# A change to a kernel

A Trainium2 kernel in raw Bass. Each change is traced through the code before it is run; then its result is given, and at the end why.

## The inputs

From the reference program:

~~~python
kernel_name = 'mk_xattn_seq_d1_seqx_r2_9a43aa'
~~~

The reference program's inputs, by name, type and shape:

~~~text
x: float32 [8, 512, 1024]
ctx_2048: float32 [8, 512, 1024]
mask_Bx1xSxS2_ff0: float32 [8, 1, 512, 512]
L0_xattn_Wq: float32 [1024, 1024]
L0_xattn_bq: float32 [1024]
L0_xattn_Wk: float32 [1024, 256]
L0_xattn_bk: float32 [256]
L0_xattn_Wv: float32 [1024, 256]
L0_xattn_bv: float32 [256]
L0_xattn_Wo: float32 [1024, 1024]
L0_xattn_bo: float32 [1024]
L0_xattn_gamma: float32 [1024]
L0_xattn_beta: float32 [1024]
~~~

## The kernel

This version passes the check below. Parts that the changes do not touch are left out, as marked.

~~~python
from contextlib import ExitStack
import concourse.bass as bass
from concourse import mybir
F32 = mybir.dt.float32
F32R = mybir.dt.float32r
ALU = mybir.AluOpType
ACT = mybir.ActivationFunctionType
P = 128
HIGHEST = 3.4028234e38
NG = 8
KD = 8
PV_PARTS = 1
BASE = {1: 256.32, 2: 463.56, 3: 671.62, 4: 879.00, 5: 1086.39, 6: 1293.78, 7: 1501.17}
PLACES = {
    "pro": {
        "x_load C": (0, 4),
        "x_turn C": (9.21, 9.85, 12.13, 13.42, 15.41, 16.34, 18.33, 20.91),
        "x_hi C": (9.97, 10.61, 12.89, 14.18, 16.17, 17.42, 19.09, 21.67),
        "x_lo C": (10.72, 12.01, 13.64, 14.93, 16.92, 19.5, 20.79, 22.42),
        "x_load X": (9.8, 15.6),
        "x_turn X": (22.64, 23.83, 25.27, 26.71, 29.87, 30.51, 32.18, 33.62),
        "x_hi X": (23.4, 24.65, 26.03, 27.47, 30.63, 31.88, 33.13, 34.38),
# ... lines 23 to 1011 left out
WINDOWS = {
# ... lines 1013 to 1019 left out
Y_TURN = {0: 2, 1: 2, 2: 3, 3: 3, 4: 3, 5: 4, 6: 4, 7: 5}
def kind_of(t, batches):
    return "pro" if t < 0 else "first" if t == 0 else "last" if t == batches - 1 else "mid"
def places_of(t, batches):
    return PLACES["second" if t == 1 else kind_of(t, batches)]
def tiles_in(t, batches):
    return [(x.rstrip("0123456789"), int(x[-1]), g) for g, xs in sorted(WINDOWS[kind_of(t, batches)].items())
            for x in xs.split()]
def depths(what, m):
    return {"h": range(4), "f": range(4, 6), "e": range(4, 8) if m < 4 else range(6, 8)}[what]
ROW_BLOCKS = ([("h", c, d) for c in range(2) for d in range(4)] + [("f", 1, 4), ("f", 1, 5)]
              + [("e", 0, 4), ("e", 0, 5), ("e", 0, 6), ("e", 1, 6), ("e", 0, 7), ("e", 1, 7)])
def steps(batches):
    entries = []
    for t in range(-1, batches):
        kind = kind_of(t, batches)
        at = places_of(t, batches)
        base = BASE[t] if kind in ("mid", "last") else 0.0
        def put(place, *entry):
            entries.append((base + place, len(entries), (t,) + entry))
        if t >= 0:
            for g in range(NG):
                put(at["stack"][g], "load_stack", g)
                for n in range(16):
                    for what in ("score", "max", "exp"):
                        put(at[what][g][n], what, g, n // 4, n % 4)
                for n in range(4):
                    put(at["turn"][g][n], "turn", g, n)
                    put(at["pv_out"][g][n], "pv_out", g, n)
                for n in range(PV_PARTS - 1):
                    put(at["pvp"][g][n], "pv", g, n)
                put(at["pv"][g], "pv", g, PV_PARTS - 1)
                for what in ("recip", "spread", "v_load", "sel", "rbc", "rbc_out", "norm"):
                    put(at[what][g], what, g)
                if kind != "last":
                    put(at["o_store"][g], "o_store", g)
            for st in range(4):
                put(at["mask"][st], "load_mask", st)
        for what in {"pro": "CX", "first": "CX", "mid": "OCX", "last": "OE"}[kind]:
# ... lines 1059 to 1068 left out
        for what, m, _ in tiles_in(t, batches):
# ... lines 1070 to 1091 left out
        for what in {"mid": "o", "last": "o"}.get(kind, ""):
# ... lines 1093 to 1113 left out
def attention_kernel(nc, x, ctx, mask, wq, bq, wk, bk, wv, bv, wo, bo, gamma, beta, out):
    B, L, D = x.shape
    S = ctx.shape[1]
    KV = wk.shape[1]
    HD = 32
    GH = D // KV
    LT = L // P
    NJ = S // 32
    SCALE = float(HD) ** -0.5
    EPS = 1e-6
    NB = B
    SLOTS = 11
    NW = 5
    assert (L, S, GH * HD, KV // HD, D // P) == (512, 512, P, NG, KD) and NB > 3
    STEPS = steps(NB)
    with ExitStack() as stack:
        def sb(name, shape, dt):
            return stack.enter_context(nc.sbuf_tensor(name, shape, dt))
        def sem(name):
            return stack.enter_context(nc.semaphore(name))
        def dram(name, shape, dt):
            return nc.dram_tensor(name, shape, dt, kind="Internal").ap()
# ... lines 1136 to 1140 left out
        o_d = dram("o_d", [NB * NG, P, L], F32)
        w_d = dram("w_d", [12, P, KD * P], F32)
        ident = sb("ident", [P, P], F32)
        pick = sb("pick", [P, HD], F32)
        bq_c = sb("bq_c", [P, NG], F32)
        bq_s = sb("bq_s", [P, NG], F32)
        bkv_c = sb("bkv_c", [P, 4], F32)
# ... lines 1148 to 1164 left out
        with nc.sbuf_tensor("w_raw", [P, NW, 2, KD // 2, P], F32) as w_raw:
# ... lines 1166 to 1170 left out
        x_t = sb("x_t", [P, 2, L], F32)
        part = sb("part", [P, 2, L], F32)
        part_hi = sb("part_hi", [P, 2, L], F32R)
        with nc.sbuf_tensor("first_c", [P, KD, 2, L], F32R) as first_c:
            pass
        turned_p = sb("turned_p", [P, NJ, GH, LT, 32], F32)
        probs = sb("probs", [P, 2, GH, S], F32)
        mask_l = sb("mask_l", [P, LT, S], F32)
        q_stack = [sb(f"q_stack{i}", [96, GH, L], F32R) for i in range(2)]
        k_stack = [sb(f"k_stack{i}", [96, S], F32R) for i in range(2)]
        v_all = sb("v_all", [P, 2, NJ * HD], F32)
        pv_sb = sb("pv_sb", [P, 4, L], F32)
        r_wide = sb("r_wide", [P, LT, GH, HD], F32)
        r_all = sb("r_all", [P, L], F32)
        o_sb = sb("o_sb", [P, L], F32)
        yT_sb = sb("yT_sb", [P, 2, L], F32)
        y_sb = sb("y_sb", [P, LT, D], F32)
        bank = [stack.enter_context(nc.psum_tensor(f"bank{i}", [P, 512], F32)) for i in range(8)]
        S_ps = bank[0:4]
        PV_ps = bank[4:8]
        C = bank[4:6]
        R_ps, Y_ps, O_ps = bank[6], bank[6], bank[7]
        consts_ready = sem("consts_ready")
        biases_in, bias_scaled = sem("biases_in"), sem("bias_scaled")
        relay_in = sem("relay_in")
# ... lines 1196 to 1200 left out
        x_turned, hi_done, lo_done = sem("x_turned"), sem("hi_done"), sem("lo_done")
        c_half = [sem("c_half0"), sem("c_half1")]
        c_full = [sem("c_full0"), sem("c_full1")]
        c_free = [sem("c_free0"), sem("c_free1")]
        part_hi_done, part_lo_done = sem("part_hi_done"), sem("part_lo_done")
        part_stored = [sem("part_stored0"), sem("part_stored1")]
        v_turned, v_in = sem("v_turned"), [sem("v_in0"), sem("v_in1")]
        mask_in = [sem(f"mask_in{i}") for i in range(4)]
        stack_in = [sem("stack_in0"), sem("stack_in1")]
        score_done, max_done, exp_done, turned = sem("score_done"), sem("max_done"), sem("exp_done"), sem("turned")
        pv_done, pv_out = sem("pv_done"), sem("pv_out")
        recip_done, spread_done = sem("recip_done"), sem("spread_done")
        rbc_done, rbc_out = sem("rbc_done"), sem("rbc_out")
        sel_done, normed, out_stored = sem("sel_done"), sem("normed"), sem("out_stored")
        rows_in, res_in = sem("rows_in"), sem("res_in")
        y_turned, y_added = sem("y_turned"), sem("y_added")
        y_stat, y_mv, y_std, y_rstd, y_mean = (sem(n) for n in ("y_stat", "y_mv", "y_std", "y_rstd", "y_mean"))
        w_used, bo_in, row_res = sem("w_used"), sem("bo_in"), sem("row_res")
        row_full, row_kept, row_biased, row_added = (sem(n) for n in ("row_full", "row_kept", "row_biased", "row_added"))
        end_added = sem("end_added")
        pv_out_v = sem("pv_out_v")
        row_mean_done, row_sq_done, row_std_done = sem("row_mean_done"), sem("row_sq_done"), sem("row_std_done")
        row_rstd_done, row_scaled = sem("row_rstd_done"), sem("row_scaled")
        z_cen, z_mul, z_done, z_stored = sem("z_cen"), sem("z_mul"), sem("z_done"), sem("z_stored")
        def wait(eng, s, n):
            if n > 0:
                eng.wait_ge(s, n)
        def direct(t, what):
            return t <= 0 or t == 1 and what == "q"
        TILE, HALF, WEIGHT, W_IN, PART, STORED, PASSED, NEW_IN_BANK = {}, {}, {}, {}, {}, {}, {}, set()
# ... lines 1231 to 1263 left out
        ROWS = [(e[2], e[3]) for e in STEPS if e[1] == "row" and e[4] == depths(e[2], e[3])[-1]]
        ROW = {x: n + 1 for n, x in enumerate(ROWS)}
        FULL = [x for x in ROWS if x[1] % 4 < 3]
        USES = [(e[2], e[3] // 4, e[4]) for e in STEPS if e[1] == "row" and e[3] % 4 == 3]
        KEPT = ROWS[:12]
# ... lines 1269 to 1271 left out
        WINDOW = {new[:3]: new[3] for new in NEW_IN_BANK}
        FIRST_TILES = [max(n for x, n in TILE.items() if x[0] == -1 and x[2] % 2 == c) for c in range(2)]
        BIASES_AT = [n for n, e in enumerate(STEPS) if e[1] == "w_load"][3] + 1
        CHUNKS = [(t, what, d) for t in range(-1, NB)
                  for what in {"pro": "CX", "first": "CX", "mid": "OCX", "last": "OE"}[kind_of(t, NB)]
                  for d in range(KD)]
        CHUNK = {x: n + 1 for n, x in enumerate(CHUNKS)}
        RING = CHUNKS[KD:]
        PLACE = {x: n for n, x in enumerate(RING)}
        THROUGH = [x for x in CHUNKS if x[1] != "E"]
        TURN = {x: n for n, x in enumerate(THROUGH)}
        def chunk_at(t, what, d):
            if (t, what) == (-1, "C"):
                return [first_c[:, d, i, :] for i in range(2)]
            n = PLACE[t, what, d] % SLOTS
            return [ring_hi[:, n, :], ring_lo[:, n, :]]
        def used_up(eng, t, what, d):
            n = PLACE.get((t, what, d), -1) - SLOTS
            if n >= 0:
                u, old, i = RING[n]
                last = {"C": (u, "kv", 3), "X": (u + 1, "q", 7), "O": (u, "o", 7)}[old]
                half_used(eng, last + (i // 4,))
        def tiles_until(t, g, c):
            return max(PASSED.get((u, w, c), 0) for u in range(t + 1) for w in range(NG) if (u, w) <= (t, g)) or FIRST_TILES[c]
        def half_used(eng, x):
            if x[1] == "b":
                eng.wait_ge(w_used, x[2] + 1)
                return
            eng.wait_ge((c_half, c_full)[x[3]][x[2] % 2], HALF[x])
        def x_no(t, what, d):
            return 16 * (t + 1) + {"C": 0, "X": 8}[what] + d + 1
        def v_no(t, m):
            return 2 * (t + 1) + m - 1
        def group(t, g):
            return NG * t + g
        def number(t, g, st, h):
            return 16 * group(t, g) + 4 * st + h
        def row_batch(t, what):
            return t if what == "e" else t - 1
        def source(t, what):
            return {"kv": (t, "C"), "Q": (t, "X"), "q": (t - 1, "X"), "o": (t, "O")}[what]
        def weight_id(what, m):
            return {"kv": 0, "q": 4, "Q": 4}[what] + m
        def queries_of(t, g):
            return (t, "q", g) if g >= 4 or t == 0 and g >= 1 else (t - 1, "Q", g)
        def y_before(t, g):
            return 0 if t == 0 else NG * (t - 1) + sum(1 for w in Y_TURN.values() if w <= g)
        def first_raw(what, half):
            return {("C", 0): probs[:, 0, :, :].rearrange("p h s -> p (h s)"),
                    ("C", 1): probs[:, 1, :, :].rearrange("p h s -> p (h s)"),
                    ("X", 0): pv_sb[:, :, :].rearrange("p r l -> p (r l)"),
                    ("X", 1): x_raw[:, :, :, :].rearrange("p b l f -> p (b l f)")}[what, half]\
                .rearrange("p (l f) -> p l f", f=128)
        def row_bank(what, m):
            return bank[m] if what == "e" else C[m % 2]
        LAST_ROWS = [x_raw[:, 0, :, :].rearrange("p l f -> p (l f)"), x_raw[:, 1, :, :].rearrange("p l f -> p (l f)"),
                     part[:, :, :].rearrange("p c l -> p (c l)"),
                     part_hi[:, :, :].bitcast(F32).rearrange("p c l -> p (c l)")]
        def row_made(eng, what, m):
            if m % 4 == 3:
                eng.wait_ge(w_used, USES.index((what, m // 4, depths(what, m)[-1])) + 1)
            else:
                eng.wait_ge(row_full, FULL.index((what, m)) + 1)
        def sums_bank(t, g):
            return S_ps[3] if (t, g) == (NB - 1, NG - 1) else R_ps
        block = stack.enter_context(nc.Block())
        @block.sync
        def _(sp):
            def load_x(t, what, p):
# ... lines 1341 to 1347 left out
                n = 8 * t + (4 if what == "X" else 0) + p
                sp.wait_ge(x_turned, 16 + max(0, 2 * (n - 1)))
                for r in range(4):
                    sp.dma_start(x_raw[32 * r:32 * (r + 1), p % 2, :, :],
                                 rows[:, :, 256 * r + 64 * p:256 * r + 64 * (p + 1)]).then_inc(x_in[p % 2], 16)
            def load_o(t, what, d):
                b = row_batch(t, what)
                n = TURN[t, what, d]
                sp.wait_ge(out_stored, 16 * (NG * b + d + 1))
                sp.wait_ge(lo_done, CHUNK[THROUGH[n - 2]])
                sp.dma_start(x_t[:, n % 2, :], o_d[NG * b + d]).then_inc(o_in[d % 2], 16)
            def load_mask(t, st):
                wait(sp, max_done, number(t - 1, NG - 1, st, 3) + 1)
                sp.dma_start(mask_l[:, st, :], mask[t, 0].rearrange("(a p) s -> p a s", p=P)[:, st, :])\
                  .then_inc(mask_in[st], 16)
            def rows_of(i):
                w, m = (wk, i) if i < 2 else (wv, i - 2) if i < 4 else (wq, i - 4)
                return [a[:, :, m * P:(m + 1) * P] for a in w.rearrange("(r k p) c -> r p k c", r=4, p=32)]
            def relay(i):
                to = w_d[i].rearrange("p (k c) -> p k c", k=KD)
                for r, rows in enumerate(rows_of(i)):
                    sp.dma_start(to[32 * r:32 * (r + 1), :, :], rows).then_inc(relay_in, 16)
# ... lines 1370 to 1393 left out
            def store_qk(t, what, m):
                sp.wait_ge(part_lo_done, PART[t, what, m])
                if what == "kv":
                    hi_dst, lo_dst, row = k_hi_d, k_lo_d, 2 * (t + 1) + m
                else:
                    hi_dst, lo_dst, row = q_hi_d, q_lo_d, NG * (t if what == "q" else t + 1) + m
                sp.dma_start(hi_dst[row], part_hi[:, m % 2, :].bitcast(F32)).then_inc(part_stored[m % 2], 16)
                sp.dma_start(lo_dst[row], part[:, m % 2, :]).then_inc(part_stored[m % 2], 16)
            def store_v(t, m):
                sp.wait_ge(v_turned, v_no(t, m))
                sp.dma_start(v_d[2 * (t + 1) + m - 2], part_hi[:, m % 2, :].bitcast(F32))\
                  .then_inc(part_stored[m % 2], 16)
            def load_stack(t, g):
                G = group(t, g)
# ... lines 1408 to 1418 left out
            def load_v(t, g):
                wait(sp, pv_done, group(t, g) - 1)
                sp.wait_ge(part_stored[g // 4], STORED[t - 1, "kv", 2 + g // 4][0])
                for r in range(4):
                    sp.dma_start(v_all[32 * r:32 * (r + 1), g % 2, :],
                                 v_d[2 * t + g // 4][HD * (g % 4):HD * (g % 4 + 1), :]).then_inc(v_in[g % 2], 16)
            for n, (t, *e) in enumerate(STEPS):
# ... lines 1426 to 1454 left out
                elif kind == "o_store":
                    G = group(t, e[1])
                    sp.wait_ge(normed, G + 1)
                    sp.dma_start(o_d[G], o_sb[:, :]).then_inc(out_stored, 16)
                elif kind == "res_load":
                    what, lt = e[1:]
                    b = row_batch(t, what)
                    wait(sp, z_stored, 64 * b)
                    sp.dma_start(y_sb[:, lt, :], x[b, lt * P:(lt + 1) * P, :]).then_inc(res_in, 16)
                elif kind == "row_res":
                    lt = e[1]
                    if lt < 2:
                        sp.wait_ge(x_turned, 16 * NB)
                    else:
                        for c in range(2):
# ... lines 1470 to 1475 left out
                elif kind == "z_store":
                    b, lt = row_batch(t, e[1]), e[2]
                    sp.wait_ge(z_done, LT * b + lt + 1)
                    sp.dma_start(out[b, lt * P:(lt + 1) * P, :], y_sb[:, lt, :]).then_inc(z_stored, 16)
            sp.wait_ge(z_stored, 64 * NB)
        @block.gpsimd
        def _(pool):
            nc.gpsimd.memset(ident[:, :], 0.0).then_inc(consts_ready, 1)
            nc.gpsimd.memset(pick[:, :], 0.0).then_inc(consts_ready, 1)
            nc.gpsimd.memset(eps_c[:, :], EPS).then_inc(consts_ready, 1)
            pool.wait_ge(consts_ready, 3)
            nc.gpsimd.affine_select(out=ident[:, :], in_=ident[:, :], compare_op=ALU.not_equal, fill=1.0, base=0,
                                    pattern=[[-1, P]], channel_multiplier=1).then_inc(consts_ready, 1)
            for c in range(4):
                pool.wait_ge(consts_ready, 4 + c)
                nc.gpsimd.affine_select(out=pick[:, :], in_=pick[:, :], compare_op=ALU.not_equal, fill=1.0,
                                        base=-32 * c, pattern=[[-1, HD]], channel_multiplier=1)\
                  .then_inc(consts_ready, 1)
            for t, *e in STEPS:
                kind = e[0]
                if kind == "w_lo":
                    n = WEIGHT[t, e[1], e[2], e[3]]
                    pool.wait_ge(w_hi_done, n + 1)
                    nc.gpsimd.tensor_tensor(w_sb[:, n % NW, 1, :, :], w_raw[:, n % NW, 1, :, :],
                                            w_sb[:, n % NW, 0, :, :].bitcast(F32), ALU.subtract).then_inc(w_lo_done, 1)
                elif kind == "lo":
                    what, m = e[1:]
                    c = m % 2
                    pool.wait_ge(part_hi_done, PART[t, what, m])
                    nc.gpsimd.tensor_tensor(part[:, c, :], part[:, c, :], part_hi[:, c, :].bitcast(F32), ALU.subtract)\
                      .then_inc(part_lo_done, 1)
                elif kind == "x_lo" and not (t == -1 and e[1] == "X") and e[1:] != ["E", 7]:
                    x = (t, e[1], e[2])
                    hi, lo = chunk_at(*x)
                    pool.wait_ge(hi_done, CHUNK[x])
                    nc.gpsimd.tensor_tensor(lo, o_sb[:, :] if e[1] == "E" else x_t[:, TURN[x] % 2, :], hi.bitcast(F32),
                                            ALU.subtract).then_inc(lo_done, 1)
                elif kind == "spread":
                    G = group(t, e[1])
                    pool.wait_ge(recip_done, G + 1)
                    wait(pool, rbc_done, G)
                    nc.gpsimd.tensor_copy(r_wide[:, :, :, :].rearrange("p a h d -> p (a h) d"),
                                          r_sums[:, :].rearrange("p (a o) -> p a o", o=1).broadcast_to([P, 16, HD]))\
# ... lines 1519 to 1545 left out
        def _(act):
            for t, *e in STEPS:
# ... lines 1548 to 1554 left out
                elif kind == "x_hi":
                    what, d = e[1:]
                    x = (t, what, d)
                    if what in "CX":
                        act.wait_ge(x_turned, x_no(*x))
                    elif what == "O":
                        act.wait_ge(o_in[d % 2], 16 * (4 * row_batch(t, what) + d // 2 + 1))
                    else:
                        act.wait_ge(normed, group(t, d) + 1)
                    used_up(act, *x)
                    nc.scalar.activation(chunk_at(*x)[0], o_sb[:, :] if what == "E" else x_t[:, TURN[x] % 2, :],
                                         ACT.Copy).then_inc(hi_done, 1)
                elif kind == "keep":
                    what, m = e[1:]
                    c = m % 2
                    if (t, what, m) == (-1, "kv", 0):
                        act.wait_ge(biases_in, 64)
                        nc.scalar.mul(bq_s[:, :], bq_c[:, :], SCALE).then_inc(bias_scaled, 1)
                        act.wait_ge(bias_scaled, 1)
# ... lines 1574 to 1588 left out
                elif kind == "exp":
                    g, st, h = e[1:]
                    n = number(t, g, st, h)
                    i = 4 * st + h
                    act.wait_ge(max_done, n + 1)
                    nc.scalar.activation(probs[:, st % 2, h, :], probs[:, st % 2, h, :], ACT.Exp, scale=-1.0,
                                         bias=shift[:, g % 2, i:i + 1], accum_out=sums[:, g % 2, i:i + 1])\
                      .then_inc(exp_done, 1)
                elif kind == "pv_out" and not (group(t, e[1]) == NG * NB - 1 and e[2] >= 2):
                    g, r = e[1:]
                    G = group(t, g)
                    if r == 0:
                        act.wait_ge(pv_done, G + 1)
                        if G:
                            act.wait_ge(sel_done, G)
                        else:
                            act.wait_ge(x_turned, 12)
                    nc.scalar.activation(pv_sb[:, r, :], PV_ps[r][:, :], ACT.Copy).then_inc(pv_out, 1)
                elif kind == "rbc_out":
                    G = group(t, e[1])
                    act.wait_ge(rbc_done, G + 1)
                    wait(act, normed, G)
                    nc.scalar.activation(r_all[:, :], sums_bank(t, e[1])[:, :], ACT.Copy).then_inc(rbc_out, 1)
                elif kind == "root":
                    act.wait_ge(y_mv, LT * (row_batch(t, e[1]) + 1))
                    nc.scalar.activation(std[:, :], mean_var[:, :, 1], ACT.Sqrt, bias=eps_c[:, :]).then_inc(y_std, 1)
                elif kind == "z":
                    what, lt = e[1:]
                    act.wait_ge(y_mean, row_batch(t, what) + 1)
                    nc.scalar.activation(y_sb[:, lt, :], y_sb[:, lt, :], ACT.Identity, scale=rstd[:, lt:lt + 1],
                                         bias=minus_mean[:, lt:lt + 1]).then_inc(z_cen, 1)
# ... lines 1620 to 1639 left out
        def _(dve):
            for t, *e in STEPS:
                kind = e[0]
                if kind == "x_turn":
# ... lines 1644 to 1654 left out
                    if n >= 2:
                        dve.wait_ge(lo_done, CHUNK[THROUGH[n - 2]])
                    nc.vector.transpose(x_t[:, n % 2, :].rearrange("p (l c) -> p l c", c=32), rows)\
                      .then_inc(x_turned, 1)
                elif kind == "pv_out" and group(t, e[1]) == NG * NB - 1 and e[2] >= 2:
                    r = e[2]
                    if r == 2:
                        dve.wait_ge(pv_done, NG * NB)
                        dve.wait_ge(sel_done, NG * NB - 1)
                    nc.vector.tensor_copy(pv_sb[:, r, :], PV_ps[r][:, :]).then_inc(pv_out_v, 1)
                elif kind == "x_lo" and (t == -1 and e[1] == "X" or e[1:] == ["E", 7]):
                    x = (t, e[1], e[2])
                    hi, lo = chunk_at(*x)
                    dve.wait_ge(hi_done, CHUNK[x])
                    nc.vector.tensor_tensor(lo, o_sb[:, :] if e[1] == "E" else x_t[:, TURN[x] % 2, :], hi.bitcast(F32),
                                            ALU.subtract).then_inc(lo_done, 1)
                elif kind == "v_turn":
                    m = e[1]
                    dve.wait_ge(c_free[m % 2], TILE[t, "kv", m])
                    nc.vector.transpose(part_hi[:, m % 2, :].bitcast(F32), part[:, m % 2, :]).then_inc(v_turned, 1)
                elif kind == "max":
                    g, st, h = e[1:]
# ... lines 1677 to 1688 left out
                elif kind == "turn":
                    g, st = e[1:]
                    G = group(t, g)
# ... lines 1692 to 1700 left out
                elif kind == "recip":
                    g = e[1]
                    G = group(t, g)
                    dve.wait_ge(exp_done, 16 * (G + 1))
                    wait(dve, spread_done, G)
                    nc.vector.reciprocal(r_sums[:, :], sums[:, g % 2, :]).then_inc(recip_done, 1)
                elif kind == "norm":
                    g = e[1]
                    G = group(t, g)
                    dve.wait_ge(sel_done, G + 1)
                    dve.wait_ge(rbc_out, G + 1)
                    if t == NB - 1 and g > 0:
                        dve.wait_ge(lo_done, CHUNK[t, "E", g - 1])
                    else:
                        wait(dve, out_stored, 16 * G)
                    nc.vector.tensor_tensor(o_sb[:, :], O_ps[:, :], r_all[:, :], ALU.mult).then_inc(normed, 1)
                elif kind == "row_add" and e[1] == "e":
                    what, m = e[1:]
                    lt, c = m % 4, m // 4
# ... lines 1720 to 1765 left out
                elif kind == "rstd":
                    b = row_batch(t, e[1])
                    dve.wait_ge(y_std, b + 1)
                    nc.vector.reciprocal(rstd[:, :], std[:, :]).then_inc(y_rstd, 1)
                    dve.wait_ge(y_rstd, b + 1)
                    nc.vector.scalar_tensor_tensor(out=minus_mean[:, :], in0=mean_var[:, :, 0], scalar=-1.0,
                                                   in1=rstd[:, :], op0=ALU.mult, op1=ALU.mult).then_inc(y_mean, 1)
        @block.tensor
        def _(pe):
            pe.wait_ge(consts_ready, 8)
            def project(t, what, m, a, b):
                c = m % 2
                x = (t, what, m)
                half = a // 12
                if a == 0:
                    wait(pe, c_free[c], TILE[x] - 1)
                    if x in WINDOW and group(t, WINDOW[x]) > 0:
                        pe.wait_ge(pv_out, 4 * (group(t, WINDOW[x]) - 1) + c + 1)
                if a % 12 == 0:
                    pe.wait_ge(w_lo_done, WEIGHT[x + (half,)] + 1)
                n_w = WEIGHT[x + (half,)] % NW
                for n in range(a, b):
                    d, third = n // 3, n % 3
                    src = source(t, what) + (d,)
                    if third == 0 and m == 0:
                        pe.wait_ge(lo_done, CHUNK[src])
                    hi, lo = chunk_at(*src)
                    mm = nc.tensor.matmul(C[c][:, :], w_sb[:, n_w, (1, 0, 0)[third], d % 4, :], (hi, lo, hi)[third],
                                          start=(n == 0), stop=(n == 23))
                if b % 12 == 0:
                    mm.then_inc((c_half, c_full)[half][c], 1)
            def project_rows(t, what, m, d):
                lt, c = m % 4, m // 4
                steps_ = depths(what, m)
                n = WEIGHT[t, "b", ROW_BLOCKS.index((what, c, d)), 0]
                if d == steps_[0]:
                    if what == "e":
                        if m < 3:
                            pe.wait_ge(max_done, number(t, NG - 1, 3, m) + 1)
                        elif m == 3:
                            pe.wait_ge(rbc_out, NG * NB)
                        elif m < 6:
                            pe.wait_ge(pv_out, 4 * (NG * NB - 1) + m - 3)
                        elif m == 6:
                            pe.wait_ge(pv_out_v, 1)
                        else:
                            pe.wait_ge(normed, NG * NB)
                    else:
                        at = ROW[what, m] - 2
                        if at > 0:
                            pe.wait_ge(row_kept, at)
                        else:
                            pe.wait_ge(c_free[m % 2], TILE[t, "o", 6 + m])
                        if m in (0, 1) or m == 4 or m == 5:
                            g = 7 if what == "f" else 5 + c
                            pe.wait_ge(pv_out, 4 * (group(t, g) - 1) + m % 2 + 1)
                pe.wait_ge(lo_done, CHUNK[t, "E", d])
                pe.wait_ge(w_lo_done, n + 1)
                hi, lo = (a[:, P * lt:P * (lt + 1)] for a in chunk_at(t, "E", d))
# ... lines 1825 to 1829 left out
            for t, *e in STEPS:
# ... lines 1831 to 1840 left out
                elif kind == "score":
# ... lines 1842 to 1844 left out
                    if st == 0 and h == 0:
                        pe.wait_ge(stack_in[b], 96 * (4 * t + g // 2 + 1))
                    wait(pe, max_done, n - 3)
                    nc.tensor.matmul(S_ps[h][:, :], q_stack[b][:, h, st * P:(st + 1) * P], k_stack[b][:, :],
                                     start=True, stop=True).then_inc(score_done, 1)
                elif kind == "pv":
                    g, n = e[1:]
                    G = group(t, g)
                    if n == 0:
                        pe.wait_ge(turned, 4 * (G + 1))
                        pe.wait_ge(v_in[g % 2], 64 * (4 * t + g // 2 + 1))
                        for c in range(2):
                            pe.wait_ge(c_free[c], tiles_until(t, g, c))
                        if t == NB - 1 and g >= 5:
                            pe.wait_ge(row_kept, 4 * (g - 4))
                        wait(pe, normed, G)
                        if g in Y_TURN.values():
                            wait(pe, y_added, y_before(t, g))
                    for jj in range(4 * n // PV_PARTS, 4 * (n + 1) // PV_PARTS):
                        for c in range(4):
                            for r in range(4):
                                j = 4 * jj + c
                                mm = nc.tensor.matmul(PV_ps[r][32 * c:32 * (c + 1), :],
                                                      v_all[32 * r:32 * (r + 1), g % 2, HD * j:HD * (j + 1)],
                                                      turned_p[32 * r:32 * (r + 1), j, :, :, :]
                                                      .rearrange("p h a c -> p (h a c)"),
                                                      start=(jj == 0), stop=(jj == 3))
                    if n == PV_PARTS - 1:
                        mm.then_inc(pv_done, 1)
                elif kind == "sel":
                    G = group(t, e[1])
                    if G < NG * NB - 1:
                        pe.wait_ge(pv_out, 4 * (G + 1))
                    else:
                        pe.wait_ge(pv_out, 4 * G + 2)
                        pe.wait_ge(pv_out_v, 2)
                    for h in range(GH):
                        mm = nc.tensor.matmul(O_ps[HD * h:HD * (h + 1), :]
                                              .rearrange("p (a r c) -> p r a c", a=LT, r=4), pick[:, :],
                                              pv_sb[:, :, P * h:P * (h + 1)].rearrange("p r (a c) -> p r a c", c=32),
                                              start=True, stop=True)
                    mm.then_inc(sel_done, 1)
                elif kind == "rbc":
                    G = group(t, e[1])
                    pe.wait_ge(spread_done, G + 1)
                    to = sums_bank(t, e[1])
                    if to is not R_ps:
                        pe.wait_ge(max_done, 16 * NG * NB)
                    for a in range(LT):
                        mm = nc.tensor.transpose(to[:, a * P:(a + 1) * P],
                                                 r_wide[:, a, :, :].rearrange("p h d -> p (h d)"), ident[:, :])
                    mm.then_inc(rbc_done, 1)
                elif kind == "y_turn":
                    what, m = e[1:]
                    n = KD * row_batch(t, what) + m
                    pe.wait_ge(c_free[m % 2], TILE[t, what, m])
                    pe.wait_ge(rbc_out, group(t, Y_TURN[m]))
                    if m > 0:
                        pe.wait_ge(y_added, n)
                    for a in range(LT):
                        mm = nc.tensor.transpose(Y_ps[:, a * P:(a + 1) * P], yT_sb[:, m % 2, a * P:(a + 1) * P],
                                                 ident[:, :])
                    mm.then_inc(y_turned, 1)
_INS = ["x", "ctx_2048", "mask_Bx1xSxS2_ff0", "L0_xattn_Wq", "L0_xattn_bq", "L0_xattn_Wk", "L0_xattn_bk",
        "L0_xattn_Wv", "L0_xattn_bv", "L0_xattn_Wo", "L0_xattn_bo", "L0_xattn_gamma", "L0_xattn_beta"]
def kernel(**inputs):
# ... lines 1911 to 1916 left out
    for name in _INS:
        a = _np.ascontiguousarray(inputs[name])
        arrays[f"in_{name}_dram"] = a
        args.append(nc.dram_tensor(f"in_{name}_dram", a.shape, _mybir.dt.from_np(a.dtype), kind="ExternalInput").ap())
    shape = inputs["x"].shape
    args.append(nc.dram_tensor("out_0_dram", shape, _mybir.dt.float32, kind="ExternalOutput").ap())
# ... lines 1923 to 1926 left out
~~~

## The check

Each version is built for the chip and then run in the instruction-level simulator with its race detector on. The run must end, and the outputs must be finite and agree with the reference within bounds. A version can fail by a data race, a semaphore race, a deadlock, NaN or inf, wrong values, a read of memory that it has not written, or a refusal by the build. The simulator fills memory that was never written with NaN and refuses most reads of bytes that still belong to an earlier tile.

## Change 1, to the kernel above

~~~diff
--- before.py
+++ after.py
@@ -1,3 +1,4 @@
+import itertools
 from contextlib import ExitStack
 import concourse.bass as bass
 from concourse import mybir
@@ -9,7 +10,7 @@
 HIGHEST = 3.4028234e38
 NG = 8
 KD = 8
-PV_PARTS = 1
+NORM_BEHIND = 4.2
 BASE = {1: 256.32, 2: 463.56, 3: 671.62, 4: 879.00, 5: 1086.39, 6: 1293.78, 7: 1501.17}
 PLACES = {
     "pro": {
@@ -1043,14 +1044,15 @@
                 for n in range(16):
                     for what in ("score", "max", "exp"):
                         put(at[what][g][n], what, g, n // 4, n % 4)
+                put(at["turn"][g][3] - 0.02, "recip", g)
+                put(at["turn"][g][3] - 0.01, "spread", g)
                 for n in range(4):
                     put(at["turn"][g][n], "turn", g, n)
-                    put(at["pv_out"][g][n], "pv_out", g, n)
-                for n in range(PV_PARTS - 1):
-                    put(at["pvp"][g][n], "pv", g, n)
-                put(at["pv"][g], "pv", g, PV_PARTS - 1)
-                for what in ("recip", "spread", "v_load", "sel", "rbc", "rbc_out", "norm"):
-                    put(at[what][g], what, g)
+                put(at["pv"][g] - 0.02, "rbc", g)
+                put(at["pv"][g] - 0.01, "rbc_out", g)
+                put(at["pv"][g], "pv", g)
+                put(at["pv"][g] + NORM_BEHIND, "norm", g)
+                put(at["v_load"][g], "v_load", g)
                 if kind != "last":
                     put(at["o_store"][g], "o_store", g)
             for st in range(4):
@@ -1141,7 +1143,6 @@
         o_d = dram("o_d", [NB * NG, P, L], F32)
         w_d = dram("w_d", [12, P, KD * P], F32)
         ident = sb("ident", [P, P], F32)
-        pick = sb("pick", [P, HD], F32)
         bq_c = sb("bq_c", [P, NG], F32)
         bq_s = sb("bq_s", [P, NG], F32)
         bkv_c = sb("bkv_c", [P, 4], F32)
@@ -1179,17 +1180,16 @@
         q_stack = [sb(f"q_stack{i}", [96, GH, L], F32R) for i in range(2)]
         k_stack = [sb(f"k_stack{i}", [96, S], F32R) for i in range(2)]
         v_all = sb("v_all", [P, 2, NJ * HD], F32)
-        pv_sb = sb("pv_sb", [P, 4, L], F32)
         r_wide = sb("r_wide", [P, LT, GH, HD], F32)
         r_all = sb("r_all", [P, L], F32)
-        o_sb = sb("o_sb", [P, L], F32)
+        o_sb = sb("o_sb", [P, 2, L], F32)
         yT_sb = sb("yT_sb", [P, 2, L], F32)
         y_sb = sb("y_sb", [P, LT, D], F32)
-        bank = [stack.enter_context(nc.psum_tensor(f"bank{i}", [P, 512], F32)) for i in range(8)]
-        S_ps = bank[0:4]
-        PV_ps = bank[4:8]
+        S_ps = [stack.enter_context(nc.psum_tensor(f"bank{i}", [P, 512], F32)) for i in range(4)]
+        O_ps = stack.enter_context(nc.psum_tensor("o_bank", [P, 4, 512], F32))
+        bank = S_ps + [O_ps[:, i, :] for i in range(4)]
         C = bank[4:6]
-        R_ps, Y_ps, O_ps = bank[6], bank[6], bank[7]
+        Y_ps, R_ps = bank[6], bank[7]
         consts_ready = sem("consts_ready")
         biases_in, bias_scaled = sem("biases_in"), sem("bias_scaled")
         relay_in = sem("relay_in")
@@ -1208,17 +1208,16 @@
         mask_in = [sem(f"mask_in{i}") for i in range(4)]
         stack_in = [sem("stack_in0"), sem("stack_in1")]
         score_done, max_done, exp_done, turned = sem("score_done"), sem("max_done"), sem("exp_done"), sem("turned")
-        pv_done, pv_out = sem("pv_done"), sem("pv_out")
+        pv_done = sem("pv_done")
         recip_done, spread_done = sem("recip_done"), sem("spread_done")
         rbc_done, rbc_out = sem("rbc_done"), sem("rbc_out")
-        sel_done, normed, out_stored = sem("sel_done"), sem("normed"), sem("out_stored")
+        normed, out_stored = sem("normed"), sem("out_stored")
         rows_in, res_in = sem("rows_in"), sem("res_in")
         y_turned, y_added = sem("y_turned"), sem("y_added")
         y_stat, y_mv, y_std, y_rstd, y_mean = (sem(n) for n in ("y_stat", "y_mv", "y_std", "y_rstd", "y_mean"))
         w_used, bo_in, row_res = sem("w_used"), sem("bo_in"), sem("row_res")
         row_full, row_kept, row_biased, row_added = (sem(n) for n in ("row_full", "row_kept", "row_biased", "row_added"))
         end_added = sem("end_added")
-        pv_out_v = sem("pv_out_v")
         row_mean_done, row_sq_done, row_std_done = sem("row_mean_done"), sem("row_sq_done"), sem("row_std_done")
         row_rstd_done, row_scaled = sem("row_rstd_done"), sem("row_scaled")
         z_cen, z_mul, z_done, z_stored = sem("z_cen"), sem("z_mul"), sem("z_done"), sem("z_stored")
@@ -1319,7 +1318,7 @@
         def first_raw(what, half):
             return {("C", 0): probs[:, 0, :, :].rearrange("p h s -> p (h s)"),
                     ("C", 1): probs[:, 1, :, :].rearrange("p h s -> p (h s)"),
-                    ("X", 0): pv_sb[:, :, :].rearrange("p r l -> p (r l)"),
+                    ("X", 0): y_sb[:, 0:2, :].rearrange("p r l -> p (r l)"),
                     ("X", 1): x_raw[:, :, :, :].rearrange("p b l f -> p (b l f)")}[what, half]\
                 .rearrange("p (l f) -> p l f", f=128)
         def row_bank(what, m):
@@ -1332,8 +1331,6 @@
                 eng.wait_ge(w_used, USES.index((what, m // 4, depths(what, m)[-1])) + 1)
             else:
                 eng.wait_ge(row_full, FULL.index((what, m)) + 1)
-        def sums_bank(t, g):
-            return S_ps[3] if (t, g) == (NB - 1, NG - 1) else R_ps
         block = stack.enter_context(nc.Block())
         @block.sync
         def _(sp):
@@ -1455,10 +1452,12 @@
                 elif kind == "o_store":
                     G = group(t, e[1])
                     sp.wait_ge(normed, G + 1)
-                    sp.dma_start(o_d[G], o_sb[:, :]).then_inc(out_stored, 16)
+                    sp.dma_start(o_d[G], o_sb[:, G % 2, :]).then_inc(out_stored, 16)
                 elif kind == "res_load":
                     what, lt = e[1:]
                     b = row_batch(t, what)
+                    if b == 0:
+                        sp.wait_ge(x_turned, 12)
                     wait(sp, z_stored, 64 * b)
                     sp.dma_start(y_sb[:, lt, :], x[b, lt * P:(lt + 1) * P, :]).then_inc(res_in, 16)
                 elif kind == "row_res":
@@ -1481,16 +1480,10 @@
         @block.gpsimd
         def _(pool):
             nc.gpsimd.memset(ident[:, :], 0.0).then_inc(consts_ready, 1)
-            nc.gpsimd.memset(pick[:, :], 0.0).then_inc(consts_ready, 1)
             nc.gpsimd.memset(eps_c[:, :], EPS).then_inc(consts_ready, 1)
-            pool.wait_ge(consts_ready, 3)
+            pool.wait_ge(consts_ready, 2)
             nc.gpsimd.affine_select(out=ident[:, :], in_=ident[:, :], compare_op=ALU.not_equal, fill=1.0, base=0,
                                     pattern=[[-1, P]], channel_multiplier=1).then_inc(consts_ready, 1)
-            for c in range(4):
-                pool.wait_ge(consts_ready, 4 + c)
-                nc.gpsimd.affine_select(out=pick[:, :], in_=pick[:, :], compare_op=ALU.not_equal, fill=1.0,
-                                        base=-32 * c, pattern=[[-1, HD]], channel_multiplier=1)\
-                  .then_inc(consts_ready, 1)
             for t, *e in STEPS:
                 kind = e[0]
                 if kind == "w_lo":
@@ -1508,7 +1501,7 @@
                     x = (t, e[1], e[2])
                     hi, lo = chunk_at(*x)
                     pool.wait_ge(hi_done, CHUNK[x])
-                    nc.gpsimd.tensor_tensor(lo, o_sb[:, :] if e[1] == "E" else x_t[:, TURN[x] % 2, :], hi.bitcast(F32),
+                    nc.gpsimd.tensor_tensor(lo, o_sb[:, e[2] % 2, :] if e[1] == "E" else x_t[:, TURN[x] % 2, :], hi.bitcast(F32),
                                             ALU.subtract).then_inc(lo_done, 1)
                 elif kind == "spread":
                     G = group(t, e[1])
@@ -1562,7 +1555,7 @@
                     else:
                         act.wait_ge(normed, group(t, d) + 1)
                     used_up(act, *x)
-                    nc.scalar.activation(chunk_at(*x)[0], o_sb[:, :] if what == "E" else x_t[:, TURN[x] % 2, :],
+                    nc.scalar.activation(chunk_at(*x)[0], o_sb[:, d % 2, :] if what == "E" else x_t[:, TURN[x] % 2, :],
                                          ACT.Copy).then_inc(hi_done, 1)
                 elif kind == "keep":
                     what, m = e[1:]
@@ -1594,21 +1587,11 @@
                     nc.scalar.activation(probs[:, st % 2, h, :], probs[:, st % 2, h, :], ACT.Exp, scale=-1.0,
                                          bias=shift[:, g % 2, i:i + 1], accum_out=sums[:, g % 2, i:i + 1])\
                       .then_inc(exp_done, 1)
-                elif kind == "pv_out" and not (group(t, e[1]) == NG * NB - 1 and e[2] >= 2):
-                    g, r = e[1:]
-                    G = group(t, g)
-                    if r == 0:
-                        act.wait_ge(pv_done, G + 1)
-                        if G:
-                            act.wait_ge(sel_done, G)
-                        else:
-                            act.wait_ge(x_turned, 12)
-                    nc.scalar.activation(pv_sb[:, r, :], PV_ps[r][:, :], ACT.Copy).then_inc(pv_out, 1)
                 elif kind == "rbc_out":
                     G = group(t, e[1])
                     act.wait_ge(rbc_done, G + 1)
                     wait(act, normed, G)
-                    nc.scalar.activation(r_all[:, :], sums_bank(t, e[1])[:, :], ACT.Copy).then_inc(rbc_out, 1)
+                    nc.scalar.activation(r_all[:, :], R_ps[:, :], ACT.Copy).then_inc(rbc_out, 1)
                 elif kind == "root":
                     act.wait_ge(y_mv, LT * (row_batch(t, e[1]) + 1))
                     nc.scalar.activation(std[:, :], mean_var[:, :, 1], ACT.Sqrt, bias=eps_c[:, :]).then_inc(y_std, 1)
@@ -1656,17 +1639,11 @@
                         dve.wait_ge(lo_done, CHUNK[THROUGH[n - 2]])
                     nc.vector.transpose(x_t[:, n % 2, :].rearrange("p (l c) -> p l c", c=32), rows)\
                       .then_inc(x_turned, 1)
-                elif kind == "pv_out" and group(t, e[1]) == NG * NB - 1 and e[2] >= 2:
-                    r = e[2]
-                    if r == 2:
-                        dve.wait_ge(pv_done, NG * NB)
-                        dve.wait_ge(sel_done, NG * NB - 1)
-                    nc.vector.tensor_copy(pv_sb[:, r, :], PV_ps[r][:, :]).then_inc(pv_out_v, 1)
                 elif kind == "x_lo" and (t == -1 and e[1] == "X" or e[1:] == ["E", 7]):
                     x = (t, e[1], e[2])
                     hi, lo = chunk_at(*x)
                     dve.wait_ge(hi_done, CHUNK[x])
-                    nc.vector.tensor_tensor(lo, o_sb[:, :] if e[1] == "E" else x_t[:, TURN[x] % 2, :], hi.bitcast(F32),
+                    nc.vector.tensor_tensor(lo, o_sb[:, e[2] % 2, :] if e[1] == "E" else x_t[:, TURN[x] % 2, :], hi.bitcast(F32),
                                             ALU.subtract).then_inc(lo_done, 1)
                 elif kind == "v_turn":
                     m = e[1]
@@ -1707,13 +1684,16 @@
                 elif kind == "norm":
                     g = e[1]
                     G = group(t, g)
-                    dve.wait_ge(sel_done, G + 1)
+                    dve.wait_ge(pv_done, G + 1)
                     dve.wait_ge(rbc_out, G + 1)
-                    if t == NB - 1 and g > 0:
-                        dve.wait_ge(lo_done, CHUNK[t, "E", g - 1])
+                    if t == NB - 1 and g > 1:
+                        dve.wait_ge(lo_done, CHUNK[t, "E", g - 2])
                     else:
-                        wait(dve, out_stored, 16 * G)
-                    nc.vector.tensor_tensor(o_sb[:, :], O_ps[:, :], r_all[:, :], ALU.mult).then_inc(normed, 1)
+                        wait(dve, out_stored, 16 * (G - 1))
+                    rows = "p (a r c) -> p r a c"
+                    nc.vector.tensor_tensor(o_sb[:, G % 2, :].rearrange(rows, a=LT, r=4),
+                                            O_ps[:, :, 0:P].rearrange("p r (a c) -> p r a c", a=LT),
+                                            r_all[:, :].rearrange(rows, a=LT, r=4), ALU.mult).then_inc(normed, 1)
                 elif kind == "row_add" and e[1] == "e":
                     what, m = e[1:]
                     lt, c = m % 4, m // 4
@@ -1772,7 +1752,7 @@
                                                    in1=rstd[:, :], op0=ALU.mult, op1=ALU.mult).then_inc(y_mean, 1)
         @block.tensor
         def _(pe):
-            pe.wait_ge(consts_ready, 8)
+            pe.wait_ge(consts_ready, 3)
             def project(t, what, m, a, b):
                 c = m % 2
                 x = (t, what, m)
@@ -1780,7 +1760,7 @@
                 if a == 0:
                     wait(pe, c_free[c], TILE[x] - 1)
                     if x in WINDOW and group(t, WINDOW[x]) > 0:
-                        pe.wait_ge(pv_out, 4 * (group(t, WINDOW[x]) - 1) + c + 1)
+                        pe.wait_ge(normed, group(t, WINDOW[x]))
                 if a % 12 == 0:
                     pe.wait_ge(w_lo_done, WEIGHT[x + (half,)] + 1)
                 n_w = WEIGHT[x + (half,)] % NW
@@ -1800,14 +1780,8 @@
                 n = WEIGHT[t, "b", ROW_BLOCKS.index((what, c, d)), 0]
                 if d == steps_[0]:
                     if what == "e":
-                        if m < 3:
+                        if m < 4:
                             pe.wait_ge(max_done, number(t, NG - 1, 3, m) + 1)
-                        elif m == 3:
-                            pe.wait_ge(rbc_out, NG * NB)
-                        elif m < 6:
-                            pe.wait_ge(pv_out, 4 * (NG * NB - 1) + m - 3)
-                        elif m == 6:
-                            pe.wait_ge(pv_out_v, 1)
                         else:
                             pe.wait_ge(normed, NG * NB)
                     else:
@@ -1818,7 +1792,7 @@
                             pe.wait_ge(c_free[m % 2], TILE[t, "o", 6 + m])
                         if m in (0, 1) or m == 4 or m == 5:
                             g = 7 if what == "f" else 5 + c
-                            pe.wait_ge(pv_out, 4 * (group(t, g) - 1) + m % 2 + 1)
+                            pe.wait_ge(normed, group(t, g))
                 pe.wait_ge(lo_done, CHUNK[t, "E", d])
                 pe.wait_ge(w_lo_done, n + 1)
                 hi, lo = (a[:, P * lt:P * (lt + 1)] for a in chunk_at(t, "E", d))
@@ -1848,57 +1822,38 @@
                     nc.tensor.matmul(S_ps[h][:, :], q_stack[b][:, h, st * P:(st + 1) * P], k_stack[b][:, :],
                                      start=True, stop=True).then_inc(score_done, 1)
                 elif kind == "pv":
-                    g, n = e[1:]
+                    g = e[1]
                     G = group(t, g)
-                    if n == 0:
-                        pe.wait_ge(turned, 4 * (G + 1))
-                        pe.wait_ge(v_in[g % 2], 64 * (4 * t + g // 2 + 1))
-                        for c in range(2):
-                            pe.wait_ge(c_free[c], tiles_until(t, g, c))
-                        if t == NB - 1 and g >= 5:
-                            pe.wait_ge(row_kept, 4 * (g - 4))
-                        wait(pe, normed, G)
-                        if g in Y_TURN.values():
-                            wait(pe, y_added, y_before(t, g))
-                    for jj in range(4 * n // PV_PARTS, 4 * (n + 1) // PV_PARTS):
-                        for c in range(4):
-                            for r in range(4):
-                                j = 4 * jj + c
-                                mm = nc.tensor.matmul(PV_ps[r][32 * c:32 * (c + 1), :],
-                                                      v_all[32 * r:32 * (r + 1), g % 2, HD * j:HD * (j + 1)],
-                                                      turned_p[32 * r:32 * (r + 1), j, :, :, :]
-                                                      .rearrange("p h a c -> p (h a c)"),
-                                                      start=(jj == 0), stop=(jj == 3))
-                    if n == PV_PARTS - 1:
-                        mm.then_inc(pv_done, 1)
-                elif kind == "sel":
-                    G = group(t, e[1])
-                    if G < NG * NB - 1:
-                        pe.wait_ge(pv_out, 4 * (G + 1))
-                    else:
-                        pe.wait_ge(pv_out, 4 * G + 2)
-                        pe.wait_ge(pv_out_v, 2)
-                    for h in range(GH):
-                        mm = nc.tensor.matmul(O_ps[HD * h:HD * (h + 1), :]
-                                              .rearrange("p (a r c) -> p r a c", a=LT, r=4), pick[:, :],
-                                              pv_sb[:, :, P * h:P * (h + 1)].rearrange("p r (a c) -> p r a c", c=32),
-                                              start=True, stop=True)
-                    mm.then_inc(sel_done, 1)
+                    pe.wait_ge(turned, 4 * (G + 1))
+                    pe.wait_ge(v_in[g % 2], 64 * (4 * t + g // 2 + 1))
+                    for c in range(2):
+                        pe.wait_ge(c_free[c], tiles_until(t, g, c))
+                    if t == NB - 1 and g >= 5:
+                        pe.wait_ge(row_kept, 4 * (g - 4))
+                    if g in Y_TURN.values():
+                        wait(pe, y_added, y_before(t, g))
+                    pe.wait_ge(rbc_out, G + 1)
+                    wait(pe, normed, G)
+                    for j in range(NJ):
+                        for h, r in itertools.product(range(GH), range(4)):
+                            mm = nc.tensor.matmul(O_ps[32 * h:32 * (h + 1), r, 0:P],
+                                                  v_all[32 * r:32 * (r + 1), g % 2, HD * j:HD * (j + 1)],
+                                                  turned_p[32 * r:32 * (r + 1), j, h, :, :].rearrange("p a c -> p (a c)"),
+                                                  start=(j == 0), stop=(j == NJ - 1))
+                    mm.then_inc(pv_done, 1)
                 elif kind == "rbc":
                     G = group(t, e[1])
                     pe.wait_ge(spread_done, G + 1)
-                    to = sums_bank(t, e[1])
-                    if to is not R_ps:
-                        pe.wait_ge(max_done, 16 * NG * NB)
+                    wait(pe, normed, G)
                     for a in range(LT):
-                        mm = nc.tensor.transpose(to[:, a * P:(a + 1) * P],
+                        mm = nc.tensor.transpose(R_ps[:, a * P:(a + 1) * P],
                                                  r_wide[:, a, :, :].rearrange("p h d -> p (h d)"), ident[:, :])
                     mm.then_inc(rbc_done, 1)
                 elif kind == "y_turn":
                     what, m = e[1:]
                     n = KD * row_batch(t, what) + m
                     pe.wait_ge(c_free[m % 2], TILE[t, what, m])
-                    pe.wait_ge(rbc_out, group(t, Y_TURN[m]))
+                    pe.wait_ge(normed, group(t, Y_TURN[m]))
                     if m > 0:
                         pe.wait_ge(y_added, n)
                     for a in range(LT):
~~~

### Trace

1. Hunks in order.
- `PV_PARTS` goes and `NORM_BEHIND = 4.2` comes. In `steps`, recip and spread move just before turn 3, rbc and rbc_out just before pv, and norm to pv + 4.2. `pv_out` and `sel` go.
- `pick` and `pv_sb` go, and `o_sb` becomes `[P, 2, L]`.
- Banks 4-7 become one tensor `O_ps [P,4,512]`; C is banks 4 and 5, `Y_ps` bank 6, `R_ps` bank 7.
- Semaphores `pv_out`, `sel_done` and `pv_out_v` go.
- `first_raw` ("X",0) uses `y_sb`; `sums_bank` goes.
- o_store reads `o_sb[:, G % 2, :]`; res_load of batch 0 waits `x_turned` 12.
- gpsimd has fewer constants. x_hi and x_lo of E read `o_sb[:, d % 2, :]`.
- norm waits `pv_done`, `rbc_out`, and `lo_done` of E g-2 or `out_stored` 16*(G-1).
- `consts_ready` on the tensor engine becomes 3. project, project_rows and y_turn wait `normed`.
- pv accumulates over 16 j into `O_ps[32h.., r, 0:P]`; rbc waits `normed`.

2. Constants. Two memsets give `consts_ready` 2, gpsimd waits 2, and one affine_select gives 3. The tensor engine waits 3. `ident` and `eps_c` are both complete by then; the count agrees.

3. Space. `pv_sb` frees 4*512*4 = 8192 bytes per partition and `pick` 128, while `o_sb` grows by 2048. SBUF shrinks. PSUM is four single banks plus one 8192-byte tensor, eight banks as before.

4. Is the new pv arithmetic right? Partition 32r+s of `turned_p` at j, h, a, c meets `v_all[32r.., 32j..]`. The output row is 32h+d, the bank 4+r, the column 32a+c. Old `sel` placed bank r, column (a, c) at position (a r c); norm now reads `O_ps` as p r a c and writes `o_sb` through "p (a r c) -> p r a c", with `r_all` read likewise. The positions match. The old code split j into jj and quadrant c and summed the quadrants with `pick`; now all 16 j accumulate in place, the same sum.

5. Do the written bits hold? For each bank r and quadrant h there is exactly one group: start at j=0, stop at j=15. Other groups in that bank lie in other quadrants, and the Trainium skill's PSUM page says groups in different quadrants are independent. Different row tiles r go to different banks, so its row-tile collision does not arise.

6. Is norm legal? Its inputs are one PSUM tensor and one SBUF tensor, which satisfies the limit of one PSUM input. Each pattern has three free dims (r, a, c). Bank slices of `O_ps` are APs, and APs are already sliced elsewhere (`a[:, P * lt:...]`).

7. Bank 7: rbc waits `normed` G, so group G-1 has been read. rbc_out reads after `rbc_done` G+1, and pv writes only after `pe.wait_ge(rbc_out, G + 1)`. Closed. `r_all`: rbc_out waits `normed` G before overwriting. Closed.

8. Banks 4 and 5: project waits `normed` for the window's group, stronger than the old `pv_out`, and pv waits `c_free` through `tiles_until`. Bank 6: y_turn waits `normed`, and pv at a `Y_TURN` window waits `y_added`. The end rows: m<4 wait the last `max` of bank m, which suffices now that the last rbc no longer uses `S_ps[3]`; m>=4 wait `normed` NG*NB. Closed.

9. recip and spread earlier: recip waits all 16 exps of the group and `spread_done` G; spread waits `rbc_done` G before rewriting `r_wide`. These wait chains remain. Could the norm at pv + 4.2 come behind a max on VectorE whose score follows a project that waits on that norm? The places are left out, so this cycle stays undecided.

10. `y_sb` as staging: the transposes of its X half are within `x_turned` 8+4 = 12, and res_load of b=0 waits 12. Closed. The load lines into `first_raw` are left out.

11. `o_sb` parity: group G = 8t+g has G%2 = g%2, so E chunk d reads slot d%2 correctly. In the last batch with g>1, norm waits `lo_done` of E g-2, whose x_lo waits the matching x_hi. Closed.

12. Otherwise norm waits `wait(dve, out_stored, 16 * (G - 1))`. By hand:
- G=0: -16, no wait. Norm 0 writes slot 0; sync sees `normed` 1 and issues store 0 (+16).
- G=1: 0, no wait. Norm 1 writes slot 1; sync sees `normed` 2 and issues store 1 (+16) on the same `out_stored`.
- G=2: waits 16, then writes slot 0, which store 0 reads.

Does 16 mean store 0 has finished? o_store on sync waits only `normed, G + 1`, never `out_stored`; nothing between the two stores waits for store 0. Both can be in flight at once. Either store's increments, or a mix such as 8 and 8, can bring the count to 16.

13. Does the shared queue order them? The Trainium skill's DMA page says completion is not FIFO per issuing engine, and that when two DMAs in flight share one semaphore a wait can pass before the earlier has landed; it asks for one semaphore per in-flight slot. So queue order does not close the suspicion.

14. Does another wait close it? load_o waits `out_stored` on sync, but O chunks exist only from "mid" batches on, after group 2 of batch 0. In batch 0 no printed line intervenes. A middle trip, G=5, waits 64: stores 0-3 wanted, while store 4 may already be issued after norm 4, and norm 4 waited only for 48. Stores 3 and 4 overlap likewise. The old line waited 16*G before each norm, which kept one store in flight; this property went with the change to two slots. Other two-slot transfers have a pair: `o_in[d % 2]`, `part_stored[m % 2]`, `v_in[g % 2]`. `out_stored` remained single.

15. On the last batch g=0 waits 16*(G-1), one store short of all 8*(NB-1); g=1 waits 16*(G-1) = all 8*(NB-1) stores, which is unambiguous.

16. Weighing. The arithmetic, PSUM ownership, constants and space hold. By the printed lines the wait of norm at G=2 can be met by increments of store 0 or store 1, unless left-out sync entries and places order the two stores; its consequence would be norm overwriting a slot still being read. The semaphore ambiguity is the direct fault and appears early, in batch 0. A deadlock from the moved norm place is possible but undecided. The forecast is a semaphore race on `out_stored`.

Verdict before the run: it fails with a semaphore race (chance of passing: 10 in 100).

### Result

The version failed with a semaphore race.

~~~text
SemaphoreRace: DVE (I-9203) waits for semaphore $151 out_stored >= 112, which can be met by SP (I-612) (incremented it to 112) and also by SP (I-652) (incremented it to 128): on hardware the wait may pass after either.
~~~

## Trying a fix

Steps 12 to 14 found it. The DVE's 112 is `16 * (G - 1)` at G=8; SP's I-612 to 112 is store 6, I-652 to 128 store 7. Store G must be issued only after store G-1 finishes; one wait at `o_store` also covers `load_o`.

~~~diff
--- before.py
+++ after.py
@@ -1453,4 +1453,5 @@
                     G = group(t, e[1])
                     sp.wait_ge(normed, G + 1)
+                    wait(sp, out_stored, 16 * G)
                     sp.dma_start(o_d[G], o_sb[:, G % 2, :]).then_inc(out_stored, 16)
                 elif kind == "res_load":
~~~

Store 7 now follows a wait for 112, so its increment comes after those that norm 8 counts; the same holds for every G and for `load_o`. No deadlock is added: the old norm wait of `16 * G` already required stores in group order on SP, and their places are unchanged. Norm may still run beside one store. Left-out places and the moved norm could hide a data race or a deadlock. Chance of passing: 77 in 100.

The patched version passed the check.

The pass confirms that ordering the stores removes the reported race; the patched version was not run on a chip. The patch cures the fault with more order than needed: two stores never overlap, though norm may still run beside the latest one. "Store G must be issued only after store G-1 finishes" is too strong: one semaphore per slot, in the declaration, `o_store`, `load_o` and norm, would also make the counts exact.

## Why change 1 failed

The deciding rule is the one on the DMA page of the Trainium skill that step 13 applies. An increment that a wait does not count is safe if ordered after the wait or after the increments counted; here it was neither. Before the change, norm G waited `16 * G` and store G waited for that norm, so its increment came after the wait. A chip could be harmed: increments of the newer store can fill in for a late engine of the older one, and norm then overwrites bytes still being read (not run).

The trace in hindsight. The right cause was reached; steps 12 and 13 decided it: the reading of norm's wait and of `o_store` in step 12 and the rule in step 13 hold. The counts of steps 3, 12, 14 and 15 recompute: 8192 and 128 freed against 2048 added, 16 at G=2, 64 at G=5, and 8*(NB-1) stores in all.

The claim of step 16 that the fault "appears early, in batch 0" rested on left-out sync entries and places, as did step 12 for G=2 ("nothing between the two stores waits for store 0") and step 14 for G=5. A left-out wait on sync could put a later store after norm's wait, which is safe. The message names a wait in batch 1; it does not say why no earlier wait was reported.

The deadlock doubt of step 9 is settled for the simulator: the patched version keeps the moved norm and ends. The rest of the arithmetic passes there too.

To carry over. When a store buffer goes from one slot to two and the reuse wait is relaxed by one store, check whether the newer store can be issued before that wait has passed, while the older one is still in flight on the same semaphore; if so, a count meant for the older store can be met by the newer one.
